# Hand-synchronised graph-transformer layer in raw Bass: five engine streams, a three-slot PSUM ring, and mask and residual work interleaved with attention

A Trainium2 kernel in raw Bass, reviewed for correctness before it was run.

## The reference

~~~python
import numpy as np
import jax
import jax.numpy as jnp
def _softmax(x, axis=-1):
    return jax.nn.softmax(x, axis=axis)
def _gelu(x):
    return jax.nn.gelu(x, approximate=True)
def _silu(x):
    return jax.nn.silu(x)
def _sigmoid(x):
    return jax.nn.sigmoid(x)
def _layernorm(x, axis=-1, eps=1e-5):
    m = jnp.mean(x, axis=axis, keepdims=True)
    v = jnp.var(x, axis=axis, keepdims=True)
    return (x - m) / jnp.sqrt(v + eps)
def _scatter_add(tgt, idx, src, axis=0):
    return tgt.at[idx].add(src)
def _segment_sum(src, seg, n):
    return jax.ops.segment_sum(src, seg, n)
kernel_name = 'mk_adj_preln_d1_adj_256_cdfd18'
def setup_inputs(seed: int = 0):
    np.random.seed(seed)
    _w = jnp.asarray
    def _rec_inputs():
        import jax
        import jax.numpy as jnp
        _gk = jax.random.key(seed)
        x = -0.0005207 + 1.001 * jax.random.normal(jax.random.fold_in(_gk, 1), (8, 2048, 256), jnp.float32)
        _a = jax.random.bernoulli(jax.random.fold_in(_gk, 2), 0.00390625, (8, 2048, 2048))
        adj = _a.astype(jnp.int32)
        return x, adj
    x, adj = _rec_inputs()
    def _L0_gnn_setup():
        import jax, jax.numpy as jnp
        import numpy as np
        DIM = 256
        HEADS = 8
        HEAD_DIM = DIM // HEADS
        DFF = 4 * DIM
        EPS = 1e-05
        def _layernorm(x, g, b):
            m = jnp.mean(x, axis=-1, keepdims=True)
            v = jnp.mean(jnp.square(x - m), axis=-1, keepdims=True)
            return (x - m) * jax.lax.rsqrt(v + EPS) * g + b
        key = jax.random.key(seed)
        ks = jax.random.split(key, 12)
        B, N = (8, 1024)
        s = 1.0 / np.sqrt(DIM)
        x = jax.random.normal(ks[0], (B, N, DIM), dtype=jnp.float32)
        adj = jax.random.randint(ks[1], (B, N, N), 0, 2, dtype=jnp.int32)
        return {'x': x, 'adj': adj, 'Wqkv': jax.random.normal(ks[2], (3 * DIM, DIM), jnp.float32) * s, 'bqkv': jnp.zeros((3 * DIM,), jnp.float32), 'Wo': jax.random.normal(ks[3], (DIM, DIM), jnp.float32) * s, 'bo': jnp.zeros((DIM,), jnp.float32), 'ln1_g': jnp.ones((DIM,), jnp.float32), 'ln1_b': jnp.zeros((DIM,), jnp.float32), 'W1': jax.random.normal(ks[4], (DFF, DIM), jnp.float32) * s, 'b1': jnp.zeros((DFF,), jnp.float32), 'W2': jax.random.normal(ks[5], (DIM, DFF), jnp.float32) * (1.0 / np.sqrt(DFF)), 'b2': jnp.zeros((DIM,), jnp.float32), 'ln2_g': jnp.ones((DIM,), jnp.float32), 'ln2_b': jnp.zeros((DIM,), jnp.float32)}
    _L0_gnn_all = _L0_gnn_setup()
    _L0_gnn_in = {k: v for k, v in _L0_gnn_all.items() if k in ('Wqkv', 'bqkv', 'Wo', 'bo', 'ln1_g', 'ln1_b', 'W1', 'b1', 'W2', 'b2', 'ln2_g', 'ln2_b', )}
    del _L0_gnn_all
    return {
        "x": x,
        "adj": adj,
        "L0_gnn_Wqkv": _L0_gnn_in["Wqkv"],
        "L0_gnn_bqkv": _L0_gnn_in["bqkv"],
        "L0_gnn_Wo": _L0_gnn_in["Wo"],
        "L0_gnn_bo": _L0_gnn_in["bo"],
        "L0_gnn_ln1_g": _L0_gnn_in["ln1_g"],
        "L0_gnn_ln1_b": _L0_gnn_in["ln1_b"],
        "L0_gnn_W1": _L0_gnn_in["W1"],
        "L0_gnn_b1": _L0_gnn_in["b1"],
        "L0_gnn_W2": _L0_gnn_in["W2"],
        "L0_gnn_b2": _L0_gnn_in["b2"],
        "L0_gnn_ln2_g": _L0_gnn_in["ln2_g"],
        "L0_gnn_ln2_b": _L0_gnn_in["ln2_b"],
    }
def reference(x, adj, L0_gnn_Wqkv, L0_gnn_bqkv, L0_gnn_Wo, L0_gnn_bo, L0_gnn_ln1_g, L0_gnn_ln1_b, L0_gnn_W1, L0_gnn_b1, L0_gnn_W2, L0_gnn_b2, L0_gnn_ln2_g, L0_gnn_ln2_b):
    import jax
    import jax.numpy as jnp
    def _L0_gnn_ref(x, adj, Wqkv, bqkv, Wo, bo, ln1_g, ln1_b, W1, b1, W2, b2, ln2_g, ln2_b):
        import jax, jax.numpy as jnp
        import numpy as np
        DIM = 256
        HEADS = 8
        HEAD_DIM = DIM // HEADS
        DFF = 4 * DIM
        EPS = 1e-05
        def _layernorm(x, g, b):
            m = jnp.mean(x, axis=-1, keepdims=True)
            v = jnp.mean(jnp.square(x - m), axis=-1, keepdims=True)
            return (x - m) * jax.lax.rsqrt(v + EPS) * g + b
        B, N, _ = x.shape
        eye = jnp.eye(N, dtype=bool)[None]
        allowed = (adj > 0) | (jnp.swapaxes(adj, 1, 2) > 0) | eye
        qkv = x @ Wqkv.T + bqkv
        q, k, v = jnp.split(qkv, 3, axis=-1)
        def heads(t):
            return t.reshape(B, N, HEADS, HEAD_DIM).transpose(0, 2, 1, 3)
        q, k, v = (heads(q), heads(k), heads(v))
        scale = 1.0 / np.sqrt(HEAD_DIM)
        scores = jnp.einsum('bhqd,bhkd->bhqk', q * scale, k)
        scores = jnp.where(allowed[:, None], scores, -jnp.inf)
        attn = jax.nn.softmax(scores, axis=-1)
        ctx = jnp.einsum('bhqk,bhkd->bhqd', attn, v)
        ctx = ctx.transpose(0, 2, 1, 3).reshape(B, N, DIM)
        attn_out = ctx @ Wo.T + bo
        x = _layernorm(x + attn_out, ln1_g, ln1_b)
        ff = jax.nn.relu(x @ W1.T + b1) @ W2.T + b2
        x = _layernorm(x + ff, ln2_g, ln2_b)
        return x
    h = jnp.maximum(_layernorm(x, axis=-1), 0.0)
    x = x + _L0_gnn_ref(h, adj, L0_gnn_Wqkv, L0_gnn_bqkv, L0_gnn_Wo, L0_gnn_bo, L0_gnn_ln1_g, L0_gnn_ln1_b, L0_gnn_W1, L0_gnn_b1, L0_gnn_W2, L0_gnn_b2, L0_gnn_ln2_g, L0_gnn_ln2_b)
    return x
_drawn_inputs = setup_inputs
def setup_inputs(seed=0):
    import zlib
    import numpy as np
    out = dict(_drawn_inputs(seed))
    spreads = {'L0_gnn_bqkv': (0.0, 0.1),
     'L0_gnn_bo': (0.0, 0.1),
     'L0_gnn_ln1_g': (1.0, 0.2),
     'L0_gnn_ln1_b': (0.0, 0.1),
     'L0_gnn_b1': (0.0, 0.1),
     'L0_gnn_b2': (0.0, 0.1),
     'L0_gnn_ln2_g': (1.0, 0.2),
     'L0_gnn_ln2_b': (0.0, 0.1)}
    factors = {}
    for name, (base, spread) in spreads.items():
        noise = np.random.default_rng([zlib.crc32(name.encode()), seed]).standard_normal(out[name].shape)
        drawn = base * np.exp(spread * noise) if base else spread * noise
        out[name] = jnp.asarray(drawn.astype(out[name].dtype))
    for name, factor in factors.items():
        out[name] = (out[name] * factor).astype(out[name].dtype)
    return out
~~~

## The kernel

A first version; none has passed the check yet.

The kernel runs a pre-norm graph attention layer over eight batches. A prep phase builds split fp16 Q and K, V and the first mask. Four query tiles per batch then run scores, exp, masking, weighted values and denominators. All PSUM traffic except the context and denominator accumulators goes through three two-bank ring slots numbered by `Uses`. The projection, MLP and norms of the previous tile, and the adjacency mask of the next one, are slotted into fixed steps of the current tile so that every engine stays busy.

~~~python
from contextlib import ExitStack
import numpy as np
import concourse.bass as bass
from concourse import mybir
F32 = mybir.dt.float32
F16 = mybir.dt.float16
BF16 = mybir.dt.bfloat16
I32 = mybir.dt.int32
U8 = mybir.dt.uint8
ALU = mybir.AluOpType
ACT = mybir.ActivationFunctionType
AX = mybir.AxisListType
RMAX = bass.bass_isa.ReduceOp.max
P = 128
D = 256
H = 8
DH = D // H
HG = P // DH
G = H // HG
F = 4 * D
FC = F // P
KD = D // P
T = 512
TJ = T // P
EPS = 1e-5
QK_SCALE = 64.0
EXP_SCALE = 1.0 / (QK_SCALE * QK_SCALE * float(np.sqrt(DH)))
RING = 3
PR = 4
LAG = 2
POST_PE = {"A": 1, "B": 10, "C0": 12, "C1": 14, "C2": 16, "C3": 19, "D0": 22, "D1": 23, "D2": 24, "D3": 25}
MASK_PE = {"M0": 4, "M1": 8, "M2": 17, "M3": 27}
POST_ACT = {"B": 10, "C0": 12, "C1": 14, "C2": 16, "C3": 19}
MASK_ACT = {"S0": 2, "S1": 6, "S2": 13, "S3": 21}
POST_DVE = {"A": 1, "N1": 3, "D0": 22, "D1": 23, "D2": 24, "D3": 25, "N2": 27, "OUT": 31}
MASK_DVE = {"M0": 4, "M1": 8, "M2": 17, "M3": 27, "EYE": 29}
POST_POOL = {"R1": 2, "G1": 4, "B1": 6, "X1": 8, "R2": 26, "G2": 28, "B2": 29}
RING_TAGS = ("A", "B", "C0", "C1", "C2", "C3", "D0", "D1", "D2", "D3", "M0", "M1", "M2", "M3")
POST_TAGS = RING_TAGS[:10]
def at(step, *tables):
    return [tag for table in tables for tag, s in table.items() if s == step]
class Uses:
    def __init__(self, steps):
        self.steps = steps
        self.start, self.place, n = {}, {}, 0
        self.start["prep"] = 0
        for c in range(TJ):
            for tag in ("T", "Q", "K", "V", "NQ", "NK", "M"):
                self.place["prep", c, tag] = n
                n += 1
        for kind, post, mask in (("first", 0, 1), ("middle", 1, 1), ("last", 1, 0)):
            self.start[kind], m = n, 0
            for i in range(steps):
                for half in range(2):
                    self.place[kind, i, half] = m
                    m += 1
                for tag in at(i, *([POST_PE] if post else []), *([MASK_PE] if mask else [])):
                    self.place[kind, tag] = m
                    m += 1
            n += m * (2 if kind == "middle" else 1)
            if kind == "middle":
                self.middle = m
        self.start["post"] = n
        for m, tag in enumerate(POST_TAGS):
            self.place["post", tag] = m
        self.total = n + len(POST_TAGS)
        assert self.total % RING == 0 and self.middle % RING == 0
    def of(self, kind, *key):
        return self.start[kind] + self.place[(kind, *key)] if kind != "prep" else self.place[(kind, *key)]
def gnn_layer(nc, x, adj, wqkvT, bqkv, woT, bo, g1, b1n, w1T, b1, w2T, b2, g2, b2n, out):
    B, N, _ = x.shape
    KT = N // P
    QT = N // T
    STEPS = G * KT
    PAIRS = STEPS // 2
    assert QT == 4 and QT == TJ
    uses = Uses(STEPS)
    stack = ExitStack()
    with stack:
        def sb(name, shape, dt):
            return stack.enter_context(nc.sbuf_tensor(name, shape, dt))
        def sem(name):
            return stack.enter_context(nc.semaphore(name))
        def scratch(name, shape, dt):
            return nc.dram_tensor(name, shape, dt, kind="Internal").ap()
        h_dram = scratch("h_dram", (B, N, D), F32)
        qk_dram = scratch("qk_dram", (B, 2, 2, D, N), F16)
        wqkv_sb = sb("wqkv_sb", [P, KD, 3 * D], F32)
        wo_sb = sb("wo_sb", [P, KD, D], F32)
        w1_sb = sb("w1_sb", [P, KD, F], F32)
        w2_sb = sb("w2_sb", [P, FC, D], F32)
        rows = sb("rows", [P, 6, D], F32)
        qk_bias = sb("qk_bias", [P, 2 * KD], F32)
        v_bias = sb("v_bias", [P, KD], F32)
        mlp_bias = sb("mlp_bias", [P, FC], F32)
        ones = sb("ones", [P, P], F32)
        ident = sb("ident", [P, P], F32)
        ident16 = sb("ident16", [P, P], BF16)
        head_ones = sb("head_ones", [P, P], BF16)
        minus_half = sb("minus_half", [P, TJ], F32)
        mask = sb("mask", [P, 2 * KT, T], U8)
        k_stack = sb("k_stack", [P, H, N], F16)
        q_stack = sb("q_stack", [P, H, T], F16)
        v_sb = sb("v_sb", [P, KT, D], F32)
        probs = sb("probs", [P, PR, HG, T], F32)
        pairs = sb("pairs", [P, 2, HG, T], F32)
        ctxT = sb("ctxT", [P, G, T], F32)
        rden = sb("rden", [P, T], F32)
        adj_rows = sb("adj_rows", [P, TJ, T], I32)
        adj_cols = sb("adj_cols", [P, TJ, T], I32)
        cols_sign = sb("cols_sign", [P, TJ, T], BF16)
        y = sb("y", [P, TJ, D], F32)
        z = sb("z", [P, TJ, D], F32)
        yT = sb("yT", [P, KD, T], F32)
        x_res = yT[:].rearrange("p k t -> p (k t)").rearrange("p (j d) -> p j d", d=D)
        mlp = sb("mlp", [P, FC, T], F32)
        stats = sb("stats", [P, TJ, 6], F32)
        mean_var = sb("mean_var", [P, TJ, 2], F32)
        var_eps = sb("var_eps", [P, TJ], F32)
        rstd = sb("rstd", [P, TJ], F32)
        pool = probs[:].rearrange("p a h t -> p (a h t)")
        def lent(offset, n, dt=F32):
            return pool[:, offset:offset + n].bitcast(dt) if dt != F32 else pool[:, offset:offset + n]
        W = TJ * D
        h_buf = [lent(i * W, W).rearrange("p (j d) -> p j d", d=D) for i in range(2)]
        hT = lent(2 * W, W).rearrange("p (k t) -> p k t", t=T)
        qk32 = [lent((3 + i) * W, W).rearrange("p (g t) -> p g t", t=T) for i in range(2)]
        high = [lent(5 * W + i * W // 2, W // 2, F16).rearrange("p (g t) -> p g t", t=T) for i in range(2)]
        low = [lent(6 * W + i * W // 2, W // 2, F16).rearrange("p (g t) -> p g t", t=T) for i in range(2)]
        square = [lent(7 * W + i * W // 2, W // 2, BF16).rearrange("p (g t) -> p g t", t=T) for i in range(2)]
        norms = sb("norms", [P, TJ, 2, G], F32)
        ring = [stack.enter_context(nc.psum_tensor(f"ring{i}", [P, 2, T], F32)) for i in range(RING)]
        ctx_ps = stack.enter_context(nc.psum_tensor("ctx_ps", [P, T], F32))
        den_ps = stack.enter_context(nc.psum_tensor("den_ps", [P, T], F32))
        filled = sem("filled")
        drained = [sem(f"drained{i}") for i in range(RING)]
        consts_made = sem("consts_made")
        half_made = sem("half_made")
        weights_loaded = sem("weights_loaded")
        bv_spread = sem("bv_spread")
        bo_made = sem("bo_made")
        bias_scaled = sem("bias_scaled")
        setup_full = sem("setup_full")
        x_loaded = [sem(f"x_loaded{i}") for i in range(2)]
        prep_stats = sem("prep_stats")
        prep_meanvar = sem("prep_meanvar")
        prep_veps = sem("prep_veps")
        prep_rstd = sem("prep_rstd")
        prep_normed = sem("prep_normed")
        h_ready = sem("h_ready")
        hres_made = sem("hres_made")
        h_stored = [sem(f"h_stored{i}") for i in range(2)]
        high_ready = sem("high_ready")
        low_ready = sem("low_ready")
        square_ready = sem("square_ready")
        qk_stored = [sem("q_stored"), sem("k_stored")]
        k_loaded = sem("k_loaded")
        rows_loaded = sem("rows_loaded")
        cols_loaded = sem("cols_loaded")
        cols_signed = sem("cols_signed")
        mask_ready = sem("mask_ready")
        q_loaded = [sem(f"q_loaded{g}") for g in range(G)]
        exp_done = sem("exp_done")
        pairs_ready = sem("pairs_ready")
        pv_done = sem("pv_done")
        den_done = sem("den_done")
        rden_ready = sem("rden_ready")
        ctx_ready = sem("ctx_ready")
        y_loaded = sem("y_loaded")
        xres_loaded = sem("xres_loaded")
        y_stats = sem("y_stats")
        y_meanvar = sem("y_meanvar")
        y_veps = sem("y_veps")
        y_rstd = sem("y_rstd")
        y_normed = sem("y_normed")
        y_scaled = sem("y_scaled")
        y_ready = sem("y_ready")
        z_ready = sem("z_ready")
        z_stats = sem("z_stats")
        z_meanvar = sem("z_meanvar")
        z_veps = sem("z_veps")
        z_rstd = sem("z_rstd")
        z_normed = sem("z_normed")
        z_scaled = sem("z_scaled")
        z_shifted = sem("z_shifted")
        out_made = sem("out_made")
        out_stored = sem("out_stored")
        N_WEIGHTS = 13
        def bank2(slot, n):
            return ring[slot][:].rearrange("p a (c n) -> p (a c) n", n=n)
        class Use:
            def __init__(self, b, kind, *key, m=0):
                u = uses.of(kind, *key)
                self.slot = u % RING
                per = uses.total // RING
                self.before = b * per + m * (uses.middle // RING) + u // RING
                self.count = b * uses.total + m * uses.middle + u + 1
                self.tile = ring[self.slot]
            def wait_filled(self, eng):
                eng.wait_ge(filled, self.count)
            def wait_drained(self, eng):
                eng.wait_ge(drained[self.slot], self.before + 1)
        def places(eng, b, unit):
            unit(b, 0, "first", 0)
            with eng.Fori(0, QT - 2) as m:
                unit(b, m + 1, "middle", m)
            unit(b, QT - 1, "last", 0)
        block = stack.enter_context(nc.Block())
        @block.sync
        def _(sp):
            for dst, src in (
                (wqkv_sb[:], wqkvT.rearrange("(k p) n -> p k n", p=P)),
                (wo_sb[:], woT.rearrange("(k p) n -> p k n", p=P)),
                (w1_sb[:], w1T.rearrange("(k p) n -> p k n", p=P)),
                (w2_sb[:], w2T.rearrange("(k p) n -> p k n", p=P)),
                (qk_bias[:], bqkv[0:2 * D].rearrange("(c p) -> p c", p=P)),
                (v_bias[:], bqkv[2 * D:3 * D].rearrange("(c p) -> p c", p=P)),
                (mlp_bias[:], b1.rearrange("(c p) -> p c", p=P)),
                *[(rows[:, i, :], v.partition_broadcast(P)) for i, v in enumerate((g1, b1n, g2, b2n, b2, bo))],
            ):
                with nc.allow_non_contiguous_dma(reason="small vectors, once"):
                    sp.dma_start(dst, src).then_inc(weights_loaded, 16)
            def load_x(b, c):
                sp.dma_start(h_buf[c % 2], x[b, c * T:(c + 1) * T, :].rearrange("(j p) d -> p j d", p=P)) \
                    .then_inc(x_loaded[c % 2], 16)
            def load_adj(b, q, piece, before):
                n = b * QT + q
                if piece:
                    before.wait_drained(sp)
                else:
                    sp.wait_ge(mask_ready, n)
                sp.dma_start(adj_rows[:], adj[b, piece * T:(piece + 1) * T, bass.ds(q * T, T)]
                             .rearrange("(j p) t -> p j t", p=P)).then_inc(rows_loaded, 16)
                sp.wait_ge(cols_signed, n * TJ + piece)
                sp.dma_start(adj_cols[:], adj[b, bass.ds(q * T, T), piece * T:(piece + 1) * T]
                             .rearrange("(j p) t -> p j t", p=P)).then_inc(cols_loaded, 16)
            def prep(b):
                for c in range(TJ):
                    if c < 2:
                        if c == 0:
                            sp.wait_ge(pv_done, b * QT * STEPS + PR)
                            sp.wait_ge(den_done, b * QT * PAIRS)
                        load_x(b, c)
                    load_adj(b, 0, c, Use(b, "prep", c - 1, "M") if c else None)
                    sp.wait_ge(hres_made, b * TJ + c + 1)
                    sp.dma_start(h_dram[b, c * T:(c + 1) * T, :].rearrange("(j p) d -> p j d", p=P), h_buf[c % 2]) \
                        .then_inc(h_stored[c % 2], 16)
                    if c + 2 < TJ:
                        sp.wait_ge(h_stored[c % 2], 16 * (b * 2 + c // 2 + 1))
                        load_x(b, c + 2)
                    for o in range(2):
                        sp.wait_ge(low_ready, b * 2 * TJ + 2 * c + o + 1)
                        for part, src in enumerate((high[o], low[o])):
                            sp.dma_start(qk_dram[b, part, o, :, c * T:(c + 1) * T]
                                         .rearrange("(g p) t -> p g t", p=P), src).then_inc(qk_stored[o], 16)
                    sp.wait_ge(qk_stored[1], 32 * (b * TJ + c + 1))
                    for r in range(4):
                        sp.dma_start(k_stack[DH * r:DH * (r + 1), :, c * T:(c + 1) * T],
                                     qk_dram[b, r % 2, 1, :, c * T:(c + 1) * T]
                                     .rearrange("(h d) t -> d h t", d=DH)).then_inc(k_loaded, 16)
            def load_q(b, q, g):
                for r in range(4):
                    sp.dma_start(q_stack[DH * r:DH * (r + 1), HG * g:HG * (g + 1), :],
                                 qk_dram[b, r // 2, 0, P * g:P * (g + 1), bass.ds(q * T, T)]
                                 .rearrange("(h d) t -> d h t", d=DH)).then_inc(q_loaded[g], 16)
            def load_residuals(b, q):
                n = b * QT + q
                sp.wait_ge(out_made, n)
                sp.dma_start(y[:], h_dram[b, bass.ds(q * T, T), :].rearrange("(j p) d -> p j d", p=P)) \
                    .then_inc(y_loaded, 16)
            def load_x_again(b, q, last_use):
                last_use.wait_filled(sp)
                sp.dma_start(x_res, x[b, bass.ds(q * T, T), :].rearrange("(j p) d -> p j d", p=P)) \
                    .then_inc(xres_loaded, 16)
            def store_out(b, q):
                sp.wait_ge(out_made, b * QT + q + 1)
                sp.dma_start(out[b, bass.ds(q * T, T), :].rearrange("(j p) d -> p j d", p=P), z[:]) \
                    .then_inc(out_stored, 16)
            def unit(b, q, kind, m):
                n = b * QT + q
                sp.wait_ge(pv_done, n * STEPS + PR)
                load_q(b, q, 1)
                if kind != "first":
                    load_residuals(b, q - 1)
                if kind != "last":
                    load_adj(b, q + 1, 0, None)
                    load_adj(b, q + 1, 1, Use(b, kind, "M0", m=m))
                    Use(b, kind, KT - 1, 1, m=m).wait_filled(sp)
                    load_q(b, q + 1, 0)
                    load_adj(b, q + 1, 2, Use(b, kind, "M1", m=m))
                    load_adj(b, q + 1, 3, Use(b, kind, "M2", m=m))
                if kind != "first":
                    load_x_again(b, q - 1, Use(b, kind, "C3", m=m))
                    store_out(b, q - 1)
            with sp.Fori(0, B) as b:
                prep(b)
                sp.wait_ge(qk_stored[0], 32 * (b * TJ + TJ))
                load_q(b, 0, 0)
                places(sp, b, unit)
                load_residuals(b, QT - 1)
                load_x_again(b, QT - 1, Use(b, "post", "C3"))
                store_out(b, QT - 1)
            sp.wait_ge(out_stored, 16 * B * QT)
            for i in range(2):
                sp.wait_ge(h_stored[i], 16 * 2 * B)
                sp.wait_ge(qk_stored[i], 32 * TJ * B)
        @block.tensor
        def _(pe):
            pe.wait_ge(consts_made, 8)
            pe.wait_ge(weights_loaded, 16 * N_WEIGHTS)
            pe.wait_ge(bv_spread, 2)
            for k in range(KD):
                mm = pe.matmul(ctx_ps[:, 0:D], yT[:, k, 0:P], wo_sb[:, k, :], start=(k == 0), stop=(k == KD - 1))
            mm.then_inc(setup_full, 1)
            pe.wait_ge(bo_made, 1)
            def take(use):
                pe.wait_ge(drained[use.slot], use.before)
            def mask_transposes(use, n, piece):
                take(use)
                pe.wait_ge(cols_signed, n * TJ + piece + 1)
                tile = use.tile[:].rearrange("p a t -> p (a t)").bitcast(BF16).rearrange("p (k t) -> p k t", t=T)
                for k in range(TJ):
                    for j in range(TJ):
                        mm = pe.transpose(tile[:, k, j * P:(j + 1) * P], cols_sign[:, j, k * P:(k + 1) * P],
                                          ident16[:])
                mm.then_inc(filled, 1)
            def prep(b):
                for c in range(TJ):
                    use = Use(b, "prep", c, "T")
                    take(use)
                    pe.wait_ge(h_ready, b * TJ + c + 1)
                    for k in range(KD):
                        for j in range(TJ):
                            mm = pe.transpose(use.tile[:, k, j * P:(j + 1) * P],
                                              h_buf[c % 2][:, j, k * P:(k + 1) * P], ident[:])
                    mm.then_inc(filled, 1)
                    for o, tag in enumerate("QK"):
                        use = Use(b, "prep", c, tag)
                        take(use)
                        Use(b, "prep", c, "T").wait_drained(pe)
                        for g in range(G):
                            for k in range(KD):
                                mm = pe.matmul(use.tile[:, g, :], wqkv_sb[:, k, o * D + g * P:o * D + (g + 1) * P],
                                               hT[:, k, :], start=(k == 0), stop=(k == KD - 1))
                        mm.then_inc(filled, 1)
                    use = Use(b, "prep", c, "V")
                    take(use)
                    for j in range(TJ):
                        for k in range(KD):
                            mm = pe.matmul(bank2(use.slot, D)[:, j, :], hT[:, k, j * P:(j + 1) * P],
                                           wqkv_sb[:, k, 2 * D:3 * D], start=(k == 0), stop=(k == KD - 1))
                    mm.then_inc(filled, 1)
                    for o, tag in enumerate(("NQ", "NK")):
                        use = Use(b, "prep", c, tag)
                        take(use)
                        pe.wait_ge(square_ready, b * 2 * TJ + 2 * c + o + 1)
                        for g in range(G):
                            mm = pe.matmul(use.tile[:, g, :], head_ones[:], square[o][:, g, :], start=True, stop=True)
                        mm.then_inc(filled, 1)
                    mask_transposes(Use(b, "prep", c, "M"), b * QT, c)
            def scores(b, q, kind, m, i):
                g, kt = divmod(i, KT)
                n = b * QT + q
                if kt == 0:
                    pe.wait_ge(q_loaded[g], 64 * (n + 1))
                if i == 0 and kind == "first":
                    pe.wait_ge(k_loaded, 64 * TJ * (b + 1))
                    Use(b, "prep", TJ - 1, "V").wait_drained(pe)
                for half in range(2):
                    use = Use(b, kind, i, half, m=m)
                    take(use)
                    for e in range(2):
                        h = HG * g + 2 * half + e
                        mm = pe.matmul(use.tile[:, e, :], k_stack[:, h, kt * P:(kt + 1) * P], q_stack[:, h, :],
                                       start=True, stop=True)
                    mm.then_inc(filled, 1)
            def denominators(n, m):
                pe.wait_ge(pairs_ready, n * PAIRS + m + 1 + 2)
                k = m % (KT // 2)
                for j in range(HG):
                    mm = pe.matmul(den_ps[DH * j:DH * (j + 1), :], ones[:, 0:DH], pairs[:, m % 2, j, :],
                                   start=(k == 0), stop=(k == KT // 2 - 1))
                mm.then_inc(den_done, 1)
            def weighted_values(n, i, probs_made):
                g, kt = divmod(i, KT)
                probs_made.wait_drained(pe)
                if kt == 0:
                    pe.wait_ge(ctx_ready, n * G + g)
                for j in range(HG):
                    h = HG * g + j
                    mm = pe.matmul(ctx_ps[DH * j:DH * (j + 1), :], v_sb[:, kt, DH * h:DH * (h + 1)],
                                   probs[:, i % PR, j, :], start=(kt == 0), stop=(kt == KT - 1))
                mm.then_inc(pv_done, 1)
            def post(tag, n, where):
                use = where(tag)
                take(use)
                if tag == "A":
                    pe.wait_ge(ctx_ready, G * (n + 1))
                    for j in range(TJ):
                        for g in range(G):
                            mm = pe.matmul(bank2(use.slot, D)[:, j, :], ctxT[:, g, j * P:(j + 1) * P],
                                           wo_sb[:, g, :], start=(g == 0), stop=(g == G - 1))
                    mm.then_inc(filled, 1)
                elif tag == "B":
                    pe.wait_ge(y_ready, n + 1)
                    for k in range(KD):
                        for j in range(TJ):
                            mm = pe.transpose(use.tile[:, k, j * P:(j + 1) * P], y[:, j, k * P:(k + 1) * P], ident[:])
                    mm.then_inc(filled, 1)
                elif tag[0] == "C":
                    where("B").wait_drained(pe)
                    for e in range(2):
                        c = 2 * int(tag[1]) + e
                        for k in range(KD):
                            mm = pe.matmul(use.tile[:, e, :], w1_sb[:, k, c * P:(c + 1) * P], yT[:, k, :],
                                           start=(k == 0), stop=(k == KD - 1))
                    mm.then_inc(filled, 1)
                else:
                    j = int(tag[1])
                    where("C3").wait_drained(pe)
                    for c in range(FC):
                        mm = pe.matmul(use.tile[:, 0, 0:D], mlp[:, c, j * P:(j + 1) * P], w2_sb[:, c, :],
                                       start=(c == 0), stop=(c == FC - 1))
                    mm.then_inc(filled, 1)
            def unit(b, q, kind, m):
                n = b * QT + q
                for i in range(STEPS + LAG):
                    if i < STEPS:
                        scores(b, q, kind, m, i)
                        for tag in at(i, *([POST_PE] if kind != "first" else []), *([MASK_PE] if kind != "last" else [])):
                            use = Use(b, kind, tag, m=m)
                            if tag[0] == "M":
                                mask_transposes(use, n + 1, int(tag[1]))
                            else:
                                post(tag, n - 1, lambda t: Use(b, kind, t, m=m))
                    if i >= 4 and i % 2 == 0:
                        denominators(n, (i - 4) // 2)
                    if i >= LAG:
                        weighted_values(n, i - LAG, Use(b, kind, i - LAG, 1, m=m))
                denominators(n, PAIRS - 1)
            with pe.Fori(0, B) as b:
                prep(b)
                places(pe, b, unit)
                for tag in POST_TAGS:
                    post(tag, b * QT + QT - 1, lambda t: Use(b, "post", t))
        @block.scalar
        def _(act):
            act.wait_ge(weights_loaded, 16 * N_WEIGHTS)
            act.mul(qk_bias[:], qk_bias[:], QK_SCALE).then_inc(bias_scaled, 1)
            act.wait_ge(bias_scaled, 1)
            def sign(n, piece, before):
                act.wait_ge(cols_loaded, 16 * (n * TJ + piece + 1))
                if piece:
                    before.wait_filled(act)
                else:
                    act.wait_ge(mask_ready, n)
                act.activation(cols_sign[:], adj_cols[:], ACT.Sign).then_inc(cols_signed, 1)
            def prep(b):
                sign(b * QT, 0, None)
                for c in range(TJ):
                    use = Use(b, "prep", c, "T")
                    use.wait_filled(act)
                    if c:
                        act.wait_ge(filled, Use(b, "prep", c - 1, "V").count)
                    act.activation(hT, use.tile[:], ACT.Copy).then_inc(drained[use.slot], 1)
                    for o, tag in enumerate("QK"):
                        use = Use(b, "prep", c, tag)
                        use.wait_filled(act)
                        act.wait_ge(low_ready, b * 2 * TJ + 2 * c + o - 1 if c else b * 2 * TJ)
                        act.wait_ge(square_ready, b * 2 * TJ + 2 * c + o - 1 if c else b * 2 * TJ)
                        for g in range(G):
                            a = act.activation(qk32[o][:, g, :], use.tile[:, g, :], ACT.Identity,
                                               bias=qk_bias[:, o * G + g:o * G + g + 1], scale=QK_SCALE)
                        a \
                        .then_inc(drained[use.slot], 1)
                    use = Use(b, "prep", c, "V")
                    use.wait_filled(act)
                    act.activation(v_sb[:, c * TJ:(c + 1) * TJ, :], bank2(use.slot, D), ACT.Copy) \
                        .then_inc(drained[use.slot], 1)
                    if c + 1 < TJ:
                        sign(b * QT, c + 1, Use(b, "prep", c, "M"))
            def post(tag, use, n):
                use.wait_filled(act)
                if tag == "B":
                    act.wait_ge(out_made, n)
                    act.activation(yT[:], use.tile[:], ACT.Copy) \
                        .then_inc(drained[use.slot], 1)
                else:
                    for e in range(2):
                        c = 2 * int(tag[1]) + e
                        a = act.activation(mlp[:, c, :], use.tile[:, e, :], ACT.Relu, bias=mlp_bias[:, c:c + 1])
                    a \
                        .then_inc(drained[use.slot], 1)
            def unit(b, q, kind, m):
                n = b * QT + q
                for i in range(STEPS):
                    for half in range(2):
                        use = Use(b, kind, i, half, m=m)
                        use.wait_filled(act)
                        act.activation(use.tile[:], use.tile[:], ACT.Exp, scale=EXP_SCALE).then_inc(exp_done, 1)
                    for tag in at(i, *([POST_ACT] if kind != "first" else []), *([MASK_ACT] if kind != "last" else [])):
                        if tag[0] == "S":
                            piece = int(tag[1])
                            sign(n + 1, piece, Use(b, kind, f"M{piece - 1}", m=m) if piece else None)
                        else:
                            post(tag, Use(b, kind, tag, m=m), n - 1)
            with act.Fori(0, B) as b:
                prep(b)
                places(act, b, unit)
                for tag in POST_ACT:
                    post(tag, Use(b, "post", tag), b * QT + QT - 1)
        @block.vector
        def _(dve):
            dve.memset(ones[:], 1.0).then_inc(consts_made, 1)
            dve.memset(minus_half[:], -0.5).then_inc(half_made, 1)
            dve.memset(head_ones[:], 0.0).then_inc(consts_made, 1)
            dve.wait_ge(consts_made, 3)
            for j in range(HG):
                dve.memset(head_ones[DH * j:DH * (j + 1), DH * j:DH * (j + 1)], 1.0).then_inc(consts_made, 1)
            dve.wait_ge(weights_loaded, 16 * N_WEIGHTS)
            for k in range(KD):
                dve.tensor_scalar(yT[:, k, 0:P], ones[:], v_bias[:, k:k + 1], None, ALU.mult).then_inc(bv_spread, 1)
            dve.wait_ge(setup_full, 1)
            dve.tensor_tensor(rows[:, 5, :], rows[:, 5, :], ctx_ps[:, 0:D], ALU.add).then_inc(bo_made, 1)
            def layer_norm_stats(t, j, made):
                return dve.bn_stats(stats[:, j, :], t[:, j, :]) if made is None else \
                    dve.bn_stats(stats[:, j, :], t[:, j, :]).then_inc(made, 1)
            def mean_and_variance(made):
                for j in range(TJ):
                    a = dve.bn_aggr(mean_var[:, j, :], stats[:, j, :])
                a.then_inc(made, 1)
            def normalise(t, made):
                for j in range(TJ):
                    a = dve.tensor_scalar(t[:, j, :], t[:, j, :], mean_var[:, j, 0:1], rstd[:, j:j + 1],
                                          ALU.subtract, ALU.mult)
                a.then_inc(made, 1)
            def mask_from(use, n, buf, piece):
                k = n * TJ + piece
                use.wait_filled(dve)
                dve.wait_ge(rows_loaded, 16 * (k + 1))
                turned = use.tile[:].rearrange("p a t -> p (a t)").bitcast(BF16)
                rows_flat = adj_rows[:].rearrange("p j t -> p (j t)")
                dst = mask[:, bass.ds(buf * KT + piece * TJ, TJ), :].rearrange("p k t -> p (k t)")
                dve.scalar_tensor_tensor(out=dst, in0=rows_flat, scalar=0.0, in1=turned, op0=ALU.is_gt, op1=ALU.max) \
                        .then_inc(drained[use.slot], 1)
            def mask_diagonal(q, buf, last_piece):
                last_piece.wait_drained(dve)
                for j in range(TJ):
                    tile = mask[:, bass.ds(buf * KT + q * TJ + j, 1), j * P:(j + 1) * P].rearrange("p a t -> p (a t)")
                    a = dve.tensor_tensor(tile, tile, ident16[:], ALU.max)
                a.then_inc(mask_ready, 1)
            def prep_norm(b, c):
                n = b * TJ + c
                t = h_buf[c % 2]
                dve.wait_ge(x_loaded[c % 2], 16 * (b * 2 + c // 2 + 1))
                for j in range(TJ):
                    a = dve.bn_stats(stats[:, j, :], t[:, j, :])
                a.then_inc(prep_stats, 1)
                dve.wait_ge(prep_stats, n + 1)
                mean_and_variance(prep_meanvar)
                dve.wait_ge(prep_rstd, n + 1)
                normalise(t, prep_normed)
                dve.wait_ge(prep_normed, n + 1)
                dve.tensor_scalar(t, t, 0.0, None, ALU.max).then_inc(h_ready, 1)
            def prep(b):
                prep_norm(b, 0)
                for c in range(TJ):
                    for o in range(2):
                        n = b * 2 * TJ + 2 * c + o
                        Use(b, "prep", c, "QK"[o]).wait_drained(dve)
                        dve.wait_ge(qk_stored[o], 32 * (b * TJ + c))
                        dve.tensor_copy(high[o], qk32[o]).then_inc(high_ready, 1)
                        dve.wait_ge(high_ready, n + 1)
                        dve.tensor_tensor(low[o], qk32[o], high[o], ALU.subtract).then_inc(low_ready, 1)
                    if c + 1 < TJ:
                        prep_norm(b, c + 1)
                    for o, tag in enumerate(("NQ", "NK")):
                        use = Use(b, "prep", c, tag)
                        use.wait_filled(dve)
                        dve.tensor_reduce(norms[:, c, o, :], use.tile[:], AX.X, ALU.max) \
                        .then_inc(drained[use.slot], 1)
                    mask_from(Use(b, "prep", c, "M"), b * QT, 0, c)
                mask_diagonal(0, 0, Use(b, "prep", TJ - 1, "M"))
            def masked(b, q, kind, m, i):
                kt = i % KT
                n = b * QT + q
                if i == 0:
                    dve.wait_ge(mask_ready, n + 1)
                dve.wait_ge(pv_done, n * STEPS + i + 1)
                dve.wait_ge(pairs_ready, n * PAIRS + i // 2 + 1)
                buf = {"first": 0, "middle": 1 - m, "last": (QT - 1) % 2}[kind]
                for half in range(2):
                    use = Use(b, kind, i, half, m=m)
                    dve.wait_ge(exp_done, n * 2 * STEPS + 2 * i + half + 1)
                    keep = mask[:, bass.ds(buf * KT + kt, 1), :]
                    dve.tensor_tensor(probs[:, i % PR, 2 * half:2 * half + 2, :], use.tile[:],
                                      keep.to_broadcast([P, 2, T]), ALU.mult) \
                        .then_inc(drained[use.slot], 1)
            def context(n, g):
                dve.wait_ge(den_done, n * PAIRS + (g + 1) * (KT // 2))
                dve.wait_ge(pv_done, n * STEPS + (g + 1) * KT + PR)
                dve.reciprocal(rden[:], den_ps[:]).then_inc(rden_ready, 1)
                dve.wait_ge(rden_ready, n * G + g + 1)
                dve.wait_ge(y_stats, n)
                dve.tensor_tensor(ctxT[:, g, :], ctx_ps[:], rden[:], ALU.mult).then_inc(ctx_ready, 1)
            def post(tag, use, n):
                if tag == "A":
                    use.wait_filled(dve)
                    dve.wait_ge(y_loaded, 16 * (n + 1))
                    dve.tensor_tensor(y[:], bank2(use.slot, D), y[:], ALU.add) \
                        .then_inc(drained[use.slot], 1)
                    use.wait_drained(dve)
                    for j in range(TJ):
                        a = dve.bn_stats(stats[:, j, :], y[:, j, :])
                    a.then_inc(y_stats, 1)
                    dve.wait_ge(y_stats, n + 1)
                    mean_and_variance(y_meanvar)
                elif tag == "N1":
                    dve.wait_ge(y_rstd, n + 1)
                    normalise(y, y_normed)
                elif tag[0] == "D":
                    j = int(tag[1])
                    use.wait_filled(dve)
                    dve.wait_ge(z_ready, n + 1)
                    dve.tensor_tensor(z[:, j, :], use.tile[:, 0, 0:D], z[:, j, :], ALU.add) \
                        .then_inc(drained[use.slot], 1)
                    use.wait_drained(dve)
                    dve.bn_stats(stats[:, j, :], z[:, j, :]).then_inc(z_stats, 1)
                    if tag == "D3":
                        dve.wait_ge(z_stats, (n + 1) * TJ)
                        mean_and_variance(z_meanvar)
                elif tag == "N2":
                    dve.wait_ge(z_rstd, n + 1)
                    normalise(z, z_normed)
                elif tag == "OUT":
                    dve.wait_ge(z_shifted, n + 1)
                    dve.wait_ge(xres_loaded, 16 * (n + 1))
                    dve.tensor_tensor(z[:], z[:], x_res, ALU.add).then_inc(out_made, 1)
            def unit(b, q, kind, m):
                n = b * QT + q
                for i in range(STEPS):
                    masked(b, q, kind, m, i)
                    if i == KT + 1:
                        context(n, 0)
                    for tag in at(i, *([POST_DVE] if kind != "first" else []), *([MASK_DVE] if kind != "last" else [])):
                        use = Use(b, kind, tag, m=m) if tag in RING_TAGS else None
                        nxt = {"first": 1, "middle": m}.get(kind)
                        if tag[0] == "M":
                            mask_from(use, n + 1, nxt, int(tag[1]))
                        elif tag == "EYE":
                            mask_diagonal(q + 1, nxt, Use(b, kind, "M3", m=m))
                        else:
                            post(tag, use, n - 1)
                context(n, 1)
            with dve.Fori(0, B) as b:
                prep(b)
                places(dve, b, unit)
                for tag in POST_DVE:
                    post(tag, Use(b, "post", tag) if tag in RING_TAGS else None, b * QT + QT - 1)
        @block.gpsimd
        def _(gp):
            gp.memset(ident[:], 0.0).then_inc(consts_made, 1)
            gp.wait_ge(consts_made, 3)
            gp.affine_select(out=ident[:], in_=ident[:], compare_op=ALU.not_equal, fill=1.0, base=0,
                             pattern=[[-1, P]], channel_multiplier=1).then_inc(consts_made, 1)
            gp.wait_ge(consts_made, 8)
            gp.tensor_copy(ident16[:], ident[:]).then_inc(consts_made, 1)
            gp.sem_inc(pv_done, PR)
            gp.sem_inc(pairs_ready, 2)
            gp.wait_ge(half_made, 1)
            def row(i):
                return rows[:, i:i + 1, :].to_broadcast([P, TJ, D])
            def inverse_deviation(veps_made, made, n):
                gp.tensor_scalar(var_eps[:], mean_var[:, :, 1], EPS, None, ALU.add).then_inc(veps_made, 1)
                gp.wait_ge(veps_made, n + 1)
                gp.tensor_tensor(rstd[:], var_eps[:], minus_half[:], ALU.pow).then_inc(made, 1)
            def prep(b):
                def squares(c):
                    for o in range(2):
                        n = b * 2 * TJ + 2 * c + o
                        Use(b, "prep", c, "QK"[o]).wait_drained(gp)
                        if c:
                            gp.wait_ge(filled, Use(b, "prep", c - 1, ("NQ", "NK")[o]).count)
                        gp.tensor_tensor(square[o], qk32[o], qk32[o], ALU.mult).then_inc(square_ready, 1)
                for c in range(TJ):
                    n = b * TJ + c
                    gp.wait_ge(prep_meanvar, n + 1)
                    inverse_deviation(prep_veps, prep_rstd, n)
                    gp.wait_ge(h_ready, n + 1)
                    gp.wait_ge(filled, Use(b, "prep", c, "T").count)
                    gp.wait_ge(bo_made, 1)
                    gp.tensor_tensor(h_buf[c % 2], h_buf[c % 2], row(5), ALU.add).then_inc(hres_made, 1)
                    squares(c)
            def pair(n, m, probs_made):
                probs_made.wait_drained(gp)
                gp.wait_ge(den_done, n * PAIRS + m - 1 if m >= 2 else n * PAIRS)
                a = (2 * m) % PR
                gp.tensor_tensor(pairs[:, m % 2], probs[:, a], probs[:, a + 1], ALU.add).then_inc(pairs_ready, 1)
            def post(tag, n):
                if tag == "R1":
                    gp.wait_ge(y_meanvar, n + 1)
                    inverse_deviation(y_veps, y_rstd, n)
                elif tag == "G1":
                    gp.wait_ge(y_normed, n + 1)
                    gp.tensor_tensor(y[:], y[:], row(0), ALU.mult).then_inc(y_scaled, 1)
                elif tag == "B1":
                    gp.wait_ge(y_scaled, n + 1)
                    gp.tensor_tensor(y[:], y[:], row(1), ALU.add).then_inc(y_ready, 1)
                elif tag == "X1":
                    gp.wait_ge(y_ready, n + 1)
                    gp.wait_ge(out_stored, 16 * n)
                    gp.tensor_tensor(z[:], y[:], row(4), ALU.add).then_inc(z_ready, 1)
                elif tag == "R2":
                    gp.wait_ge(z_meanvar, n + 1)
                    inverse_deviation(z_veps, z_rstd, n)
                elif tag == "G2":
                    gp.wait_ge(z_normed, n + 1)
                    gp.tensor_tensor(z[:], z[:], row(2), ALU.mult).then_inc(z_scaled, 1)
                else:
                    gp.wait_ge(z_scaled, n + 1)
                    gp.tensor_tensor(z[:], z[:], row(3), ALU.add).then_inc(z_shifted, 1)
            def unit(b, q, kind, m):
                n = b * QT + q
                for i in range(STEPS):
                    if i % 2:
                        pair(n, i // 2, Use(b, kind, i, 1, m=m))
                    for tag in at(i, *([POST_POOL] if kind != "first" else [])):
                        post(tag, n - 1)
            with gp.Fori(0, B) as b:
                prep(b)
                places(gp, b, unit)
                for tag in POST_POOL:
                    post(tag, b * QT + QT - 1)
def kernel(x, adj, L0_gnn_Wqkv, L0_gnn_bqkv, L0_gnn_Wo, L0_gnn_bo, L0_gnn_ln1_g, L0_gnn_ln1_b,
           L0_gnn_W1, L0_gnn_b1, L0_gnn_W2, L0_gnn_b2, L0_gnn_ln2_g, L0_gnn_ln2_b):
    import concourse.bacc as bacc
    from concourse.bass_utils import run_bass_kernel_spmd
    def flat(a):
        return np.ascontiguousarray(a)
    arrays = {
        "x": flat(x), "adj": flat(adj),
        "wqkvT": flat(np.asarray(L0_gnn_Wqkv).T), "bqkv": flat(L0_gnn_bqkv),
        "woT": flat(np.asarray(L0_gnn_Wo).T), "bo": flat(L0_gnn_bo),
        "g1": flat(L0_gnn_ln1_g), "b1n": flat(L0_gnn_ln1_b),
        "w1T": flat(np.asarray(L0_gnn_W1).T), "b1": flat(L0_gnn_b1),
        "w2T": flat(np.asarray(L0_gnn_W2).T), "b2": flat(L0_gnn_b2),
        "g2": flat(L0_gnn_ln2_g), "b2n": flat(L0_gnn_ln2_b),
    }
    nc = bacc.Bacc("TRN2", target_bir_lowering=False, num_devices=1)
    args = [nc.dram_tensor(f"in_{k}", a.shape, mybir.dt.from_np(a.dtype), kind="ExternalInput").ap()
            for k, a in arrays.items()]
    out = nc.dram_tensor("out", x.shape, F32, kind="ExternalOutput").ap()
    gnn_layer(nc, *args, out)
    r = run_bass_kernel_spmd(nc, [{f"in_{k}": a for k, a in arrays.items()}], core_ids=[0])
    return r.results[0]["out"]
~~~

## The check

The check is the build for the chip, then a run in the instruction-level simulator with its race detector on. The run must end, and the outputs must be finite and agree with the reference within bounds. The ways it can end:

A. it passes
B. a data race: two accesses to the same memory (SBUF, PSUM or DRAM) that nothing orders, a PSUM bank conflict among them
C. a semaphore race: a wait that different increments can meet, or an increment or clear that is not ordered with a wait and can change what the wait sees
D. deadlock or hang: instructions wait on each other for ever, whether the build finds the cycle, the simulator stops, or the run times out
E. NaN or inf turns up in an output or on the way
F. wrong values: finite, but they differ from the reference by more than the check allows
G. a read of memory that was never written or still holds another tile's data, or an access out of bounds
H. the build refuses the kernel: no space, an operand or instruction that the hardware rules do not allow, or a check of the builder such as low-precision accumulation
I. the chip stops the program with an error

## The review, before the run

**Space.** The SBUF tensors sum to about 210.7 KB per partition, against roughly 213 KB usable. PSUM holds three two-bank ring slots plus `ctx_ps` and `den_ps`, exactly eight banks.

**Ring numbering.** Uses per batch are 28 + 68 + 2·78 + 74 + 10 = 336. Both 336 and 78 divide by 3. PE's issue order matches `Uses.place`. `drained[slot]` has two incrementing engines, but `take` serialises each slot's uses.

**Probs, pairs, denominators.** The head starts `sem_inc(pv_done, PR)` and `sem_inc(pairs_ready, 2)` turn the waits in `masked` into "step i-4 consumed", which is right for four buffers. `den_done` guards `pairs[m % 2]`. `ctx_ready` stops PE from restarting `ctx_ps` or `den_ps` before DVE has read them.

**Prep.** `hT`, `qk32`, `high`, `low` and `square` each have a reuse wait with the right count. The SP/ACT/DVE chain for pieces 0 to 3 closes without a cycle. `consts_made` reaches 3 and 8 in only one way.

**Mask and numerics.** The orientation of `adj_rows` against the transposed `cols_sign` is right, as are the buffer parity (0, 1, 0, 1) and the diagonal. Folding the V bias through Wo is valid because each softmax row sums to 1. The scores are small enough for exp without a max. `norms` is never used.

**Doubtful: `h_stored`.** `h_buf` is lent from `probs`. For c = 2 and 3, nothing in the batch waits on `h_stored` before `masked(0)` overwrites `probs[:, 0]`, or before `load_residuals` reads `h_dram`. Only later DMAs on the same queue are waited on (`qk_stored`). The Trainium skill's page "DMA: Bandwidth & Descriptors" says completion on one issuing engine is not FIFO. A detector that does not order one queue's DMAs would report this.

**Least trusted: SP's order in `unit` against ACT's `MASK_ACT`.** SP does, in sequence:

- `load_adj(b, q + 1, 1, Use(b, kind, "M0", m=m))`
- `Use(b, kind, KT - 1, 1, m=m).wait_filled(sp)`
- `load_q(b, q + 1, 0)`
- `load_adj(b, q + 1, 2, ...)`

With KT = 16, piece 2 of the next adjacency is not requested until PE has filled step 15, half 1.

ACT runs `"S2": 13`. Right after the two exps of step 13 it enters `sign(n + 1, 2, ...)`, which begins `act.wait_ge(cols_loaded, 16 * (n * TJ + piece + 1))`. In batch 0's first tile that needs 16·(4 + 3) = 112. Four prep loads plus pieces 0 and 1 give only 96.

Can PE reach step 15, half 1 while ACT is held there? In the "first" tile, M0 and M1 are the only extra uses so far. The local indices are therefore:

| use | local index |
|---|---|
| 13h1 | 29 |
| 14h0 | 30 |
| 14h1 | 31 |
| 15h0 | 32 |
| 15h1 | 33 |

Adding the 28 prep uses, 15h1 is use 61, slot 1, and `take` waits for `drained[1]` ≥ 20. Slot 1's twentieth use is number 58, which is 14h0. DVE drains 14h0 in `masked(14)` only after `exp_done` for it. ACT issues that exp only after `S2`.

The cycle is closed:

1. ACT at S2 waits for the piece 2 DMA.
2. SP waits for `filled` of 15h1.
3. PE waits for the drain of 14h0.
4. DVE waits for the exp of 14h0.
5. ACT is at S2.

No other engine increments any of these semaphores. Three slots let PE run at most to 15h0, one use short. No timing changes this.

S0 and S1 are fine, because pieces 0 and 1 precede SP's wait. S3 at step 21 is also fine on its own, because it needs only M2 drained at step 17. Issuing piece 2 before the wait for 15h1 would match the step tables.

The stop comes in the first query tile of batch 0, before any output is stored. Only a build refusal or a detector report on the `h_buf`/`probs` alias could come earlier.

Chances: A 3%, B 12%, C 3%, D 74%, E 1%, F 2%, G 1%, H 3%, I 1%.

Forecast: D.

## The result

The version deadlocked.

~~~text
DeadlockException: Deadlock detected!
simulate(): machine quiescent with 26 timeline(s) still parked — deadlock:
  core 0 I-1158: parked on DeviceAcquire { device: Engine { engine: PE, component: WAIT_STAGE }, role: OTHER, parts: DeviceParts { mask: 65535, mode: 0 } }
  core 0 I-1158: parked on SemWait { wait: SyncWait { sync_type: semaphore, id: 102, ant_name: Some("drained1"), wait_mode: sem_ge_reg, wait_value: None, wait_reg: Some("PE_tmp_1152") }, receive_overhead_ns: 29 }
  core 0 I-1159: parked on DeviceAcquire { device: Engine { engine: PE, component: WAIT_STAGE }, role: OTHER, parts: DeviceParts { mask: 65535, mode: 0 } }
  core 0 I-1161: parked on DeviceAcquire { device: Engine { engine: PE, component: WAIT_STAGE }, role: OTHER, parts: DeviceParts { mask: 65535, mode: 0 } }
  core 0 I-1162: parked on DeviceAcquire { device: Engine { engine: PE, component: WAIT_STAGE }, role: OTHER, parts: DeviceParts { mask: 65535, mode: 0 } }
  core 0 I-1163: parked on DeviceAcquire { device: Engine { engine: PE, component: WAIT_STAGE }, role: OTHER, parts: DeviceParts { mask: 65535, mode: 0 } }
  core 0 I-1164: parked on DeviceAcquire { device: Engine { engine: PE, component: WAIT_STAGE }, role: OTHER, parts: DeviceParts { mask: 65535, mode: 0 } }
  core 0 I-1166: parked on DeviceAcquire { device: Engine { engine: PE, component: WAIT_STAGE }, role: OTHER, parts: DeviceParts { mask: 65535, mode: 0 } }
  core 0 I-3201: parked on SemWait { wait: SyncWait { sync_type: semaphore, id: 129, ant_name: Some("cols_loaded"), wait_mode: sem_ge_reg, wait_value: None, wait_reg: Some("Activation_tmp_3197") }, receive_overhead_ns: 4 }
  core 0 I-359: parked on SemWait { wait: SyncWait { sync_type: semaphore, id: 100, ant_name: Some("filled"), wait_mode: sem_ge_reg, wait_value: None, wait_reg: Some("SP_tmp_356") }, receive_overhead_ns: 0 }
  core 0 I-4488: parked on SemWait { wait: SyncWait { sync_type: semaphore, id: 134, ant_name: Some("exp_done"), wait_mode: sem_ge_reg, wait_value: None, wait_reg: Some("DVE_tmp_4485") }, receive_overhead_ns: 7 }
  core 0 I-4490: parked on DeviceAcquire { device: Engine { engine: DVE, component: WAIT_STAGE }, role: OTHER, parts: DeviceParts { mask: 65535, mode: 0 } }
  core 0 I-6243: parked on SemWait { wait: SyncWait { sync_type: semaphore, id: 102, ant_name: Some("drained1"), wait_mode: sem_ge_reg, wait_value: None, wait_reg: Some("Pool_tmp_6239") }, receive_overhead_ns: 8 }
  Core 0: PE waits for ACT, ACT waits for SP, SP waits for PE.
  The program has branches, so an instruction said to be still to come may never run.
[cut]
~~~

## The repair

A later version passed the same check. Against the failing version:

~~~diff
--- before.py
+++ after.py
@@ -285,9 +285,9 @@
                 if kind != "last":
                     load_adj(b, q + 1, 0, None)
                     load_adj(b, q + 1, 1, Use(b, kind, "M0", m=m))
+                    load_adj(b, q + 1, 2, Use(b, kind, "M1", m=m))
                     Use(b, kind, KT - 1, 1, m=m).wait_filled(sp)
                     load_q(b, q + 1, 0)
-                    load_adj(b, q + 1, 2, Use(b, kind, "M1", m=m))
                     load_adj(b, q + 1, 3, Use(b, kind, "M2", m=m))
                 if kind != "first":
                     load_x_again(b, q - 1, Use(b, kind, "C3", m=m))
~~~

## Why

**The fault.** In `unit` on the sync engine, this order appears:

- `load_adj(b, q + 1, 1, Use(b, kind, "M0", m=m))`
- `Use(b, kind, KT - 1, 1, m=m).wait_filled(sp)`
- `load_q(b, q + 1, 0)`
- `load_adj(b, q + 1, 2, Use(b, kind, "M1", m=m))`

With KT = 16, piece 2 of the next adjacency is requested only after PE has filled step 15, half 1. ACT's table has `"S2": 13`, so ACT demands piece 2 after the exps of step 13 and before those of step 14.

**Count in the first tile of batch 0.** Prep takes 28 ring uses. In kind "first" the only extra uses before step 15 are M0 and M1.

- 14h0 has local index 30 and is use 58, in slot 1.
- 15h0 is use 60, in slot 0. It needs 13h1 (use 57) drained, which happens.
- 15h1 is use 61, in slot 1. `take` waits for `drained[1]` ≥ 20, and the twentieth slot 1 use is 58, which is 14h0.

**Who is parked where.**

- ACT finishes 28 exps and enters `sign(n + 1, 2, ...)`. It waits for `cols_loaded` ≥ 16·(4 + 2 + 1) = 112. Four prep pieces plus pieces 0 and 1 give 96.
- SP stands at the wait for 15h1, before `load_adj` of piece 2. It needs `filled` ≥ 62, and PE has made 61.
- PE stands at `take` for 15h1, before its matmuls, waiting on `drained1`.
- DVE stands in `masked` at step 14, half 0. It needs `exp_done` ≥ 29, and ACT has made 28.

These are the four semaphores in the tool's list: `cols_loaded`, `filled`, `drained1` and `exp_done`. The summary line is "PE waits for ACT, ACT waits for SP, SP waits for PE". In the code the link from PE to ACT runs through DVE's drain of 14h0. Pool's entry on `drained1` fits `pair` at step 15, which needs 15h1 drained (count 21). Pool is held up by the cycle but is not part of it.

The middle tiles have the same cycle by count. There 15h1 is local use 37 and shares a slot with 14h1 (use 34), and 15h0 (36) already needs 14h0 (33). The failing run stopped before them.

**The repair.** The whole difference is one moved line: `load_adj(b, q + 1, 2, ...)` now precedes the wait for 15h1. Its own conditions are M1 drained (DVE, step 8) and `cols_signed` at 6 (S1, step 6). Both come before step 13 on their engines. Piece 2 therefore arrives for S2, ACT goes on to the exps of step 14, 14h0 is drained, and PE fills 15h1.

This cures the cycle: no wait was dropped or weakened. `load_q(b, q + 1, 0)` keeps its place after the wait for 15h1, so the first half of `q_stack` is still not overwritten before its last reader. Piece 3 stays behind that wait without harm, since it needs M2 at step 17 and ACT asks for it at step 21. The repaired version passed.

**Not settled.** The tool prints no wait values (`wait_value: None`), so the numbers come from the code. The message is cut, and how the tool folded DVE out of its summary is not shown.

## On a chip

A chip would hang too: the waits and increments are the kernel's own instructions, and no timing lets PE pass `take` for 15h1. This rests on the code, and on the Trainium skill's page "Debugging Trainium Hangs", which lists an unsatisfiable set of semaphore waits among the causes of a kernel hang; no chip run is shown.

## The review in hindsight

The review was right, and the step that decided it was setting SP's program order against `MASK_ACT` and then counting ring uses. Having seen piece 2 requested only after 15h1, it asked whether PE could reach 15h1 while ACT stood at S2. It answered with slot numbers: use 61 waits for use 58 to be drained. With more slots the same order could have been harmless, so that count was necessary. The four parked semaphores it predicted for ACT, SP, PE and DVE are those the tool names, and the reorder it proposed is the repair.

The runner-up, the `h_buf`/`probs` alias and `h_stored` for c = 2 and 3, got 12%. The repaired version leaves those lines untouched and passed, so the simulator's detector did not report them in that run. Whether a chip would go wrong there is not shown.

One small gap lies in "S3 at step 21 is also fine on its own, because it needs only M2 drained at step 17". The request for piece 3 also sits behind SP's wait for 15h1. Step 15 precedes step 21, so the conclusion holds.

## What to carry to other kernels

When one queue issues loads for several consumers, list its waits in program order and set each beside the step at which every consumer needs what is issued behind it. When a load needed at step 13 stands behind a wait that only step 15 can satisfy, ask whether the producer can run that far ahead while the consumer is held at step 13. Count the ring uses between the two, including the extra ones put in by step tables, and look at the producer's other waits, to see how far it can run.
